# A change to a kernel

A Trainium2 kernel in raw Bass. Each change is traced through the code before it is run; then its result is given, and at the end why.

## The inputs

From the reference program:

~~~python
kernel_name = 'mk_dlrm_tower_d1_rec_r8_1dcc26'
~~~

The reference program's inputs, by name, type and shape:

~~~text
dense_ctx: float32 [512, 16]
ids: int32 [512, 32]
tbl_0: float32 [12500, 256]
tbl_1: float32 [1250, 256]
tbl_2: float32 [12500, 256]
tbl_3: float32 [1000, 256]
tbl_4: float32 [12500, 256]
tbl_5: float32 [1250, 256]
tbl_6: float32 [1250, 256]
tbl_7: float32 [1250, 256]
tbl_8: float32 [1250, 256]
tbl_9: float32 [12500, 256]
tbl_10: float32 [12500, 256]
tbl_11: float32 [1250, 256]
tbl_12: float32 [1000, 256]
tbl_13: float32 [1000, 256]
tbl_14: float32 [1250, 256]
tbl_15: float32 [1250, 256]
tbl_16: float32 [12500, 256]
tbl_17: float32 [12500, 256]
tbl_18: float32 [1250, 256]
tbl_19: float32 [1000, 256]
tbl_20: float32 [12500, 256]
tbl_21: float32 [1250, 256]
tbl_22: float32 [1250, 256]
tbl_23: float32 [1250, 256]
tbl_24: float32 [1000, 256]
tbl_25: float32 [1250, 256]
tbl_26: float32 [1250, 256]
tbl_27: float32 [1250, 256]
tbl_28: float32 [1000, 256]
tbl_29: float32 [1000, 256]
tbl_30: float32 [1000, 256]
tbl_31: float32 [1250, 256]
W_top1: float32 [512, 512]
b_top1: float32 [512]
W_top2: float32 [512, 256]
b_top2: float32 [256]
W_top3: float32 [256, 1]
~~~

## The kernel

This version passes the check below.

~~~python
from contextlib import ExitStack
import concourse.bass as bass
import numpy as np
from concourse import mybir
F32 = mybir.dt.float32
I32 = mybir.dt.int32
ALU = mybir.AluOpType
ACT = mybir.ActivationFunctionType
P = 128
B = 512
F = 32
D = 256
KD = D // P
CTX = 16
H1, H2 = 512, 256
KH1, KH2 = H1 // P, H2 // P
J = P // F
TILES = B // J
UNIT = 8
UNITS = TILES // UNIT
GRAM_PAIRS = TILES // 2
RING = 8
XT_RING = 8
S = F // 2
Q = 4
MM = S // Q
N = 128
WARM = 14
FIRST = 4
BATCHES = 4
BT = TILES // BATCHES
HOT = (1, 2)
LAST = BATCHES - 1
HOT_ROWS = (1000, 1000, 1000, 1250)
HF = len(HOT_ROWS)
HOT_FIELD = F - HF
CHUNKS = [-(-r // P) for r in HOT_ROWS]
CHUNK_AT = [sum(CHUNKS[:f]) for f in range(HF)]
MOST = max(CHUNKS)
def chunk_rows(f, c):
    return min(P, HOT_ROWS[f] - P * c)
A = 4
GATHERS = HOT_FIELD // A
PAIR = [p for b in range(BATCHES)
        for p in ([(b, v, i) for v in range(2) for i in range(GATHERS)] if b in HOT
                  else [(b, t) for t in range(BT // 2)])]
PAIRS = len(PAIR)
LAST_PAIR = PAIRS - 1
PLAIN = [p for p in range(PAIRS) if PAIR[p][0] not in HOT]
def gram_of(p):
    b, t = PAIR[p]
    return BT // 2 * b + t
def pairs_before(q):
    b, t = divmod(q, BT // 2)
    return PAIR.index((b, t // UNIT, GATHERS - 1) if b in HOT else (b, t)) + 1
GRAMS = []
for step in range(PAIRS):
    at = sum(map(len, GRAMS))
    due = [q for q in range(at, GRAM_PAIRS) if pairs_before(q) <= step]
    GRAMS.append(due[:2] if len(due) >= UNIT or (len(due) > 1 and PAIR[step][0] not in HOT) else due[:1])
STEP = {q: step for step in range(PAIRS) for q in GRAMS[step]}
ENDED = [[q // 4 for q in GRAMS[step] if q % 4 == 3] for step in range(PAIRS)]
TURN = []
for b in range(LAST):
    step = STEP[BT // 2 * b + BT // 2 - 1] + 2
    while max(map(len, GRAMS[step:step + 4])) > 1:
        step += 1
    TURN.append(step)
SHARE = 22
HOT_FROM = 6
def passes(step):
    layers = [{4: 16, 5: 4}.get(step - t, 10 if 0 <= step - t < 4 else 0) for t in TURN]
    return 4 + 8 * len(GRAMS[step]) + sum(layers)
HOT_LIST = [(HF * h + f, k, c) for h in range(len(HOT)) for f in range(HF) for k in range(KD) for c in range(CHUNKS[f])]
HOTS, at = [], 0
for step in range(PAIRS):
    many = max(0, (SHARE - passes(step)) // 2) if step >= HOT_FROM else 0
    HOTS.append(HOT_LIST[at:at + many])
    at += len(HOTS[-1])
HOT_BEGINS = {f: min(s for s in range(PAIRS) if any(x[0] == f for x in HOTS[s])) for f in range(HF * len(HOT))}
HOT_ENDS = {f: max(s for s in range(PAIRS) if any(x[0] == f for x in HOTS[s])) for f in range(HF * len(HOT))}
LAST_UNIT = UNITS - 1
CELLS = [(j, q) for j in range(J) for q in range(Q)]
DVE_CELLS, ACT_CELLS = CELLS[:9], CELLS[9:]
LAST_CELLS = [CELLS[:7], CELLS[7:13], CELLS[13:]]
LANE = np.arange(F)[:, None]
SLOT = np.arange(S)[None, :]
TAKES_UPPER = np.where(LANE < S, LANE >= SLOT, LANE - S < SLOT)
def samples(batch):
    return slice(batch * N, (batch + 1) * N)
def dlrm_tower(nc, table, ids, eye, takes_upper, ctx_t, w1z, w1c, b1, w2, b2, w3, y):
    with ExitStack() as stack:
        def sbuf(name, shape, dt=F32):
            return stack.enter_context(nc.sbuf_tensor(name, shape, dt))
        def psum(name, shape):
            return stack.enter_context(nc.psum_tensor(name, shape, F32))
        def sem(name):
            return stack.enter_context(nc.semaphore(name))
        ids_sb = sbuf("ids_sb", [P, B // J + 1], I32)
        row_number = sbuf("row_number", [P, B // J], I32)
        rows = sbuf("rows", [P, RING, D])
        identity = sbuf("identity", [P, P])
        b1_sb = sbuf("b1_sb", [P, KH1])
        b2_sb = sbuf("b2_sb", [P, KH2])
        w3_sb = sbuf("w3_sb", [P, KH2])
        upper_sb = sbuf("upper_sb", [P, UNIT, S], I32)
        row_number_t = sbuf("row_number_t", [P, len(HOT), F], I32)
        hot_number = sbuf("hot_number", [P, len(HOT), J, GATHERS], I32)
        ids_bc = sbuf("ids_bc", [P, J, HF, B // J + 1], I32)
        table_row = sbuf("table_row", [P, MOST], I32)
        hot_table = sbuf("hot_table", [P, sum(CHUNKS), D])
        one_hot = sbuf("one_hot", [P, 2, MOST, J, F])
        hot_xt = sbuf("hot_xt", [P, len(HOT), J, KD, F, F])
        xt = sbuf("xt", [P, XT_RING, 2, KD, P])
        slots = sbuf("slots", [P, 2, UNIT, F])
        z = sbuf("z", [P, MM, B])
        ctx_sb = sbuf("ctx_sb", [CTX, B])
        w1c_sb = sbuf("w1c_sb", [CTX, H1])
        w1z_sb = sbuf("w1z_sb", [P, MM, H1])
        w2_sb = sbuf("w2_sb", [P, KH1, H2])
        h1_sb = sbuf("h1_sb", [P, KH1, N])
        h2_sb = sbuf("h2_sb", [P, KH2, N])
        y_sb = sbuf("y_sb", [1, B])
        xt_ps = [psum(f"xt_ps{i}", [P, 2, KD, P]) for i in range(2)]
        gram_ps = [psum(f"gram_ps{i}", [P, UNIT, J, F]) for i in range(2)]
        mlp_ps = psum("mlp_ps", [P, 4, N])
        hot_ps = psum("hot_ps", [P, 2, J, KD, F])
        ids_loaded = sem("ids_loaded")
        identity_loaded = sem("identity_loaded")
        upper_loaded = sem("upper_loaded")
        ctx_loaded = sem("ctx_loaded")
        w1_loaded = sem("w1_loaded")
        b1_loaded = sem("b1_loaded")
        b2_loaded = sem("b2_loaded")
        w3_loaded = sem("w3_loaded")
        w2_loaded = sem("w2_loaded")
        ids_bc_loaded = sem("ids_bc_loaded")
        hot_loaded = [sem(f"hot_table{f}_loaded") for f in range(HF)]
        table_rows = sem("table_rows")
        one_hot_ready = sem("one_hot_ready")
        hot_done = sem("hot_fields_done")
        hot_copied = sem("hot_field_pairs_copied")
        turned = sem("row_numbers_turned")
        hot_numbered = sem("hot_numbered")
        numbered = sem("numbered")
        rows_landed = [sem(f"rows_landed{i}") for i in range(RING)]
        transposed = sem("pairs_transposed")
        xt_ready = [sem("xt_even_ready"), sem("xt_odd_ready")]
        last_xt_ready = [sem("xt_126_ready"), sem("xt_127_ready")]
        gram_ready = sem("gram_pairs_ready")
        blocks_ready = sem("blocks_ready")
        last_blocks_ready = sem("last_blocks_ready")
        slots_ready = sem("slots_ready")
        z_dve = sem("z_dve")
        z_act = sem("z_act")
        z_pool = sem("z_pool")
        h1_done = sem("h1_done")
        h1_ready = sem("h1_ready")
        h2_done = sem("h2_done")
        h2_ready = sem("h2_ready")
        y_done = sem("y_done")
        y_ready = sem("y_ready")
        y_stored = sem("y_stored")
        def h1_ps(batch, n):
            if batch == LAST and n < 2:
                return xt_ps[n][:, 0, 0, :]
            if batch == LAST:
                return gram_ps[0][:, UNIT // 2 * (n - 2)].rearrange("p j f -> p (j f)")
            return mlp_ps[:, n % 2, :]
        def tile_ps(n):
            return xt_ps[0][:, 0] if n == 2 * PAIRS - 1 else xt_ps[n // 2 % 2][:, n % 2]
        def product_ps(t):
            if t >= TILES - 2:
                return mlp_ps[:, t % 2, :]
            return gram_ps[t // UNIT % 2][:, t % UNIT].rearrange("p j f -> p (j f)")
        def h2_ps(batch, n):
            if batch == LAST and n == 1:
                return hot_ps[:, 0].rearrange("p j k f -> p (j k f)")[:, 0:N]
            return mlp_ps[:, 2 + n, :]
        def y_ps(batch):
            return mlp_ps[0:1, 0, :]
        def hot_place(pair):
            h, f = divmod(2 * pair, HF)
            return hot_xt[:, h, :, :, :, HOT_FIELD + f:HOT_FIELD + f + 2].rearrange("p j k s f -> p f (j k) s")
        block = stack.enter_context(nc.Block())
        @block.sync
        def _(sp):
            sp.dma_start(ids_sb[:], ids).then_inc(ids_loaded, 16)
            sp.dma_start(identity[:], eye).then_inc(identity_loaded, 16)
            def load_table(f):
                at = table.shape[0] - sum(HOT_ROWS[f:])
                full = HOT_ROWS[f] // P
                held = hot_table[:, CHUNK_AT[f]:CHUNK_AT[f + 1] if f + 1 < HF else sum(CHUNKS), :]
                sp.dma_start(held[:, 0:full, :], table[at:at + P * full, :].rearrange("(c p) d -> p c d", p=P)
                             ).then_inc(hot_loaded[f], 16)
                sp.dma_start(held[0:chunk_rows(f, full), full, :], table[at + P * full:at + HOT_ROWS[f], :]
                             ).then_inc(hot_loaded[f], 16)
            sp.wait_ge(transposed, 1)
            sp.dma_start(upper_sb[:], takes_upper).then_inc(upper_loaded, 16)
            sp.dma_start(ids_bc[:], ids.rearrange("(j f) t -> j f t", f=F)[None, :, HOT_FIELD:F, :]
                         .broadcast_to(ids_bc.shape)).then_inc(ids_bc_loaded, 16)
            load_table(0)
            sp.wait_ge(transposed, 3)
            load_table(1)
            sp.dma_start(ctx_sb[:], ctx_t).then_inc(ctx_loaded, 16)
            sp.dma_start(w1c_sb[:], w1c).then_inc(ctx_loaded, 16)
            sp.wait_ge(transposed, 6)
            load_table(2)
            sp.dma_start(w1z_sb[:], w1z).then_inc(w1_loaded, 16)
            sp.wait_ge(transposed, 9)
            load_table(3)
            sp.dma_start(b1_sb[:], b1).then_inc(b1_loaded, 16)
            sp.dma_start(w2_sb[:], w2.rearrange("(k p) n -> p k n", p=P)).then_inc(w2_loaded, 16)
            sp.dma_start(b2_sb[:], b2).then_inc(b2_loaded, 16)
            sp.dma_start(w3_sb[:], w3).then_inc(w3_loaded, 16)
            sp.wait_ge(y_ready, LAST + 1)
            sp.dma_start(y.rearrange("b o -> o b"), y_sb[:]).then_inc(y_stored, 16)
            sp.wait_ge(y_stored, 16)
        def spread(engine, copy, cells, done, u):
            engine.wait_ge(slots_ready, u + 1 if u < LAST_UNIT else u + 2)
            b, v = divmod(u, BT // UNIT)
            for j, q in cells:
                held = slots[F * j:F * j + F, u % 2, :, 0:S].rearrange("p g (m q) -> p m g q", q=Q)
                if b in HOT:
                    to = z[F * q:F * q + F, :, samples(b)].rearrange("p m (g j v) -> p m g j v", j=J, v=J)[:, :, :, j, v]
                else:
                    to = z[F * q:F * q + F].rearrange("p m (g j) -> p m g j", j=J)[:, :, UNIT * u:UNIT * (u + 1), j]
                last = copy(to, held[:, :, :, q])
            last.then_inc(done, 1)
        @block.gpsimd
        def _(pool):
            nc.gpsimd.iota(table_row[:], [[P, MOST]], base=0, channel_multiplier=1).then_inc(table_rows, 1)
            def gather(n, numbers):
                nc.gpsimd.indirect_dma_start(
                    rows[:, n % RING, :], None, table, bass.IndirectOffsetOnAxis(ap=numbers, axis=0),
                ).then_inc(rows_landed[n % RING], 16)
            for p in range(PAIRS):
                if p in (0, FIRST // 2):
                    pool.wait_ge(numbered, 1 if p == 0 else 2)
                if p >= RING // 2:
                    pool.wait_ge(transposed, p - RING // 2 + 1)
                b = PAIR[p][0]
                if b in HOT:
                    pool.wait_ge(hot_numbered, 1)
                for n in range(2):
                    if b in HOT:
                        v, i = PAIR[p][1:]
                        gather(2 * p + n, hot_number[:, HOT.index(b), 2 * v + n, i:i + 1])
                    else:
                        t = BT * b + 2 * PAIR[p][1] + n
                        gather(2 * p + n, row_number[:, t:t + 1])
            spread(pool, nc.gpsimd.tensor_copy, LAST_CELLS[2], z_pool, LAST_UNIT)
        def copy_pair(engine, copy, p):
            engine.wait_ge(transposed, p + 1)
            if PAIR[p][0] in HOT:
                b, v, i = PAIR[p]
                to = hot_xt[:, HOT.index(b), 2 * v:2 * v + 2, :, :, A * i:A * (i + 1)].rearrange("p j k s a -> p (j k) a s")
                held = xt_ps[p % 2][:].rearrange("p n k (a s) -> p (n k) a s", a=A)
                copy(to, held).then_inc(xt_ready[p % 2], 1)
                return
            place = PLAIN.index(p)
            if place >= XT_RING:
                engine.wait_ge(gram_ready, gram_of(PLAIN[place - XT_RING]) + 1)
            copy(xt[:, place % XT_RING], xt_ps[p % 2][:]).then_inc(xt_ready[p % 2], 1)
        LAST_PLACE = len(PLAIN) - 1
        def copy_last(engine, copy, i):
            engine.wait_ge(gram_ready, gram_of(PLAIN[LAST_PLACE - XT_RING]) + 1)
            engine.wait_ge(transposed, LAST_PAIR + 1 + i)
            copy(xt[:, LAST_PLACE % XT_RING, i], tile_ps(2 * LAST_PAIR + i)).then_inc(last_xt_ready[i], 1)
        def take_blocks(engine, copy, quadrants, u, tiles, pairs, done):
            engine.wait_ge(gram_ready, pairs)
            if u >= 2:
                engine.wait_ge(z_dve, u - 1)
                engine.wait_ge(z_act, u - 1)
            for j in quadrants:
                held = gram_ps[u % 2][F * j:F * j + F, tiles, j, :]
                if pairs == GRAM_PAIRS:
                    held = mlp_ps[F * j:F * j + F, 0:2, :].rearrange("p g (j f) -> p g j f", j=J)[:, :, j, :]
                last = copy(slots[F * j:F * j + F, u % 2, tiles, :], held)
            last.then_inc(done, 1)
        ALL, FIRST_SIX, LAST_TWO = slice(0, UNIT), slice(0, UNIT - 2), slice(UNIT - 2, UNIT)
        @block.vector
        def _(dve):
            def take_upper(u, tiles, taken, times):
                dve.wait_ge(upper_loaded, 16)
                dve.wait_ge(taken, times)
                nc.vector.copy_predicated(slots[:, u % 2, tiles, 0:S], upper_sb[:, tiles, :],
                                          slots[:, u % 2, tiles, S:F]).then_inc(slots_ready, 1)
            def relu2(batch, n):
                dve.wait_ge(b2_loaded, 16)
                dve.wait_ge(h2_done, batch * KH2 + (n + 1 if batch == LAST else KH2))
                nc.vector.tensor_scalar(h2_sb[:, n, 0:N], h2_ps(batch, n), b2_sb[:, n:n + 1], 0.0,
                                        ALU.add, ALU.max).then_inc(h2_ready, 1)
            def keep_y(batch):
                dve.wait_ge(y_done, batch + 1)
                nc.vector.tensor_copy(y_sb[0:1, samples(batch)], y_ps(batch)).then_inc(y_ready, 1)
            def unit(u):
                take_blocks(dve, nc.vector.tensor_copy, (0, 1), u, ALL, UNIT // 2 * (u + 1), blocks_ready)
                take_upper(u, ALL, blocks_ready, 2 * (u + 1))
                spread(dve, nc.vector.tensor_copy, DVE_CELLS, z_dve, u)
            dve.wait_ge(ids_loaded, 16)
            for tiles in (slice(0, FIRST), slice(FIRST, TILES)):
                some = ids_sb[:, tiles]
                nc.vector.tensor_tensor(row_number[:, tiles], some, ids_sb[:, TILES:TILES + 1].broadcast_to(some.shape),
                                        ALU.add).then_inc(numbered, 1)
            dve.wait_ge(numbered, 2)
            for h, b in enumerate(HOT):
                done = nc.vector.transpose(row_number_t[:, h, :], row_number[:, BT * b:BT * (b + 1)])
            done.then_inc(turned, 1)
            dve.wait_ge(turned, 1)
            for a in range(A):
                for j in range(J):
                    done = nc.vector.tensor_copy(hot_number[F * a:F * a + F, :, j, :],
                                                 row_number_t[F * j:F * j + F, :, a:HOT_FIELD:A])
            done.then_inc(hot_numbered, 1)
            def mark(field):
                h, f = divmod(field, HF)
                c = CHUNKS[f]
                if field == 0:
                    dve.wait_ge(ids_bc_loaded, 16)
                    dve.wait_ge(table_rows, 1)
                if field >= 2:
                    dve.wait_ge(hot_done, field - 1)
                to = one_hot[:, field % 2, 0:c]
                number = ids_bc[:, :, f, BT * HOT[h]:BT * (HOT[h] + 1)]
                nc.vector.tensor_tensor(to, number[:, None].broadcast_to(to.shape),
                                        table_row[:, 0:c, None, None].broadcast_to(to.shape),
                                        ALU.is_equal).then_inc(one_hot_ready, 1)
            for p in range(LAST_PAIR):
                if p % 2 == 0:
                    copy_pair(dve, nc.vector.tensor_copy, p)
                for u in ENDED[p]:
                    unit(u)
                for field in HOT_BEGINS:
                    if p == (HOT_ENDS[field - 2] + 1 if field >= 2 else HOT_FROM - 2):
                        mark(field)
                for batch in range(LAST):
                    if p == TURN[batch] + KH1:
                        for n in range(KH2):
                            relu2(batch, n)
                    if p == TURN[batch] + KH1 + 1:
                        keep_y(batch)
            copy_last(dve, nc.vector.tensor_copy, 0)
            take_blocks(dve, nc.vector.tensor_copy, (0, 1), LAST_UNIT, FIRST_SIX, GRAM_PAIRS - 1, blocks_ready)
            take_upper(LAST_UNIT, FIRST_SIX, blocks_ready, 2 * UNITS)
            take_blocks(dve, nc.vector.tensor_copy, (0, 1), LAST_UNIT, LAST_TWO, GRAM_PAIRS, last_blocks_ready)
            take_upper(LAST_UNIT, LAST_TWO, last_blocks_ready, 2)
            spread(dve, nc.vector.tensor_copy, LAST_CELLS[0], z_dve, LAST_UNIT)
            for n in range(KH2):
                relu2(LAST, n)
            keep_y(LAST)
        @block.scalar
        def _(act):
            def relu1(batch, n):
                act.wait_ge(b1_loaded, 16)
                act.wait_ge(h1_done, batch * KH1 + (n + 1))
                nc.scalar.activation(h1_sb[:, n, 0:N], h1_ps(batch, n), ACT.Relu,
                                     bias=b1_sb[:, n:n + 1]).then_inc(h1_ready, 1)
            def copy_hot(pair):
                act.wait_ge(hot_done, 2 * (pair + 1))
                nc.scalar.copy(hot_place(pair), hot_ps[:].rearrange("p f j k s -> p f (j k) s")).then_inc(hot_copied, 1)
            for p in range(LAST_PAIR):
                for pair in range(HF * len(HOT) // 2):
                    if p == HOT_ENDS[2 * pair + 1] + 1:
                        copy_hot(pair)
                for u in ENDED[p]:
                    take_blocks(act, nc.scalar.copy, (2, 3), u, ALL, UNIT // 2 * (u + 1), blocks_ready)
                if p % 2 == 1:
                    copy_pair(act, nc.scalar.copy, p)
                for u in ENDED[p - 1] if p else []:
                    spread(act, nc.scalar.copy, ACT_CELLS, z_act, u)
                for batch in range(LAST):
                    if TURN[batch] <= p < TURN[batch] + KH1:
                        relu1(batch, p - TURN[batch])
            take_blocks(act, nc.scalar.copy, (2, 3), LAST_UNIT, FIRST_SIX, GRAM_PAIRS - 1, blocks_ready)
            copy_last(act, nc.scalar.copy, 1)
            take_blocks(act, nc.scalar.copy, (2, 3), LAST_UNIT, LAST_TWO, GRAM_PAIRS, last_blocks_ready)
            spread(act, nc.scalar.copy, LAST_CELLS[1], z_act, LAST_UNIT)
            for n in range(KH1):
                relu1(LAST, n)
        @block.tensor
        def _(pe):
            def transpose(n):
                pe.wait_ge(rows_landed[n % RING], 16 * (n // RING + 1))
                for k in range(KD):
                    done = nc.tensor.transpose(tile_ps(n)[:, k, :], rows[:, n % RING, k * P:(k + 1) * P], identity[:])
                return done
            def transposes(p):
                if p >= 2:
                    pe.wait_ge(xt_ready[p % 2], p // 2)
                transpose(2 * p)
                transpose(2 * p + 1).then_inc(transposed, 1)
            def last_transposes():
                pe.wait_ge(xt_ready[1], LAST_PAIR // 2)
                transpose(2 * LAST_PAIR).then_inc(transposed, 1)
                pe.wait_ge(xt_ready[0], LAST_PAIR // 2 + 1)
                transpose(2 * LAST_PAIR + 1).then_inc(transposed, 1)
            def product(t):
                b, rest = divmod(t, BT)
                for k in range(KD):
                    if b in HOT:
                        v, g = divmod(rest, UNIT)
                        x = hot_xt[:, HOT.index(b), v, k, J * g:J * (g + 1), :].rearrange("p s f -> p (s f)")
                    else:
                        x = xt[:, PLAIN.index(PAIR.index((b, rest // 2))) % XT_RING, t % 2, k, :]
                    done = nc.tensor.matmul(product_ps(t), x, x, start=(k == 0), stop=(k == KD - 1))
                return done
            def hot(field, k, c):
                h, f = divmod(field, HF)
                if k == 0 and c == 0:
                    if h == 0:
                        pe.wait_ge(hot_loaded[f], 32)
                    pe.wait_ge(one_hot_ready, field + 1)
                    if field >= 2 and field % 2 == 0:
                        pe.wait_ge(hot_copied, field // 2)
                r = chunk_rows(f, c)
                done = nc.tensor.matmul(hot_ps[:, field % 2, :, k, :], hot_table[0:r, CHUNK_AT[f] + c, k * P:(k + 1) * P],
                                        one_hot[0:r, field % 2, c], start=(c == 0), stop=(c == CHUNKS[f] - 1))
                if k == KD - 1 and c == CHUNKS[f] - 1:
                    done.then_inc(hot_done, 1)
            def gram(q):
                u = q // 4
                last = pairs_before(q) - 1
                if q // (BT // 2) in HOT:
                    if q % UNIT == 0:
                        pe.wait_ge(xt_ready[0], last // 2 + 1)
                        pe.wait_ge(xt_ready[1], (last + 1) // 2)
                        pe.wait_ge(hot_copied, HF // 2 * (HOT.index(q // (BT // 2)) + 1))
                else:
                    pe.wait_ge(xt_ready[last % 2], last // 2 + 1)
                if q % 4 == 0 and u >= 2:
                    pe.wait_ge(blocks_ready, 2 * (u - 1))
                product(2 * q)
                product(2 * q + 1).then_inc(gram_ready, 1)
            def last_gram():
                pe.wait_ge(y_ready, LAST)
                pe.wait_ge(last_xt_ready[0], 1)
                product(TILES - 2)
                pe.wait_ge(last_xt_ready[1], 1)
                product(TILES - 1).then_inc(gram_ready, 1)
            def context(batch, n):
                pe.wait_ge(ctx_loaded, 32)
                if batch and n == 0:
                    pe.wait_ge(y_ready, batch)
                nc.tensor.matmul(h1_ps(batch, n), w1c_sb[:, n * P:(n + 1) * P], ctx_sb[:, samples(batch)],
                                 start=True, stop=False)
            def z_complete(batch):
                pe.wait_ge(w1_loaded, 16)
                pe.wait_ge(z_dve, BT // UNIT * (batch + 1))
                pe.wait_ge(z_act, BT // UNIT * (batch + 1))
                if batch == LAST:
                    pe.wait_ge(z_pool, 1)
            def layer1(batch, n):
                for m in range(MM):
                    done = nc.tensor.matmul(h1_ps(batch, n), w1z_sb[:, m, n * P:(n + 1) * P], z[:, m, samples(batch)],
                                            start=False, stop=(m == MM - 1))
                done.then_inc(h1_done, 1)
            def layer2(batch, n, chunks):
                pe.wait_ge(w2_loaded, 16)
                for k in chunks:
                    pe.wait_ge(h1_ready, batch * KH1 + (k + 1))
                    last = nc.tensor.matmul(h2_ps(batch, n), w2_sb[:, k, n * P:(n + 1) * P],
                                            h1_sb[:, k, 0:N], start=(k == 0), stop=(k == KH1 - 1))
                    if k == KH1 - 1:
                        last.then_inc(h2_done, 1)
            def layer3(batch):
                pe.wait_ge(w3_loaded, 16)
                for k in range(KH2):
                    pe.wait_ge(h2_ready, batch * KH2 + (k + 1 if batch == LAST else KH2))
                    last = nc.tensor.matmul(y_ps(batch), w3_sb[:, k:k + 1], h2_sb[:, k, 0:N], start=(k == 0),
                                            stop=(k == KH2 - 1))
                last.then_inc(y_done, 1)
            pe.wait_ge(identity_loaded, 16)
            for p in range(LAST_PAIR):
                transposes(p)
                for q in GRAMS[p]:
                    gram(q)
                for batch in range(LAST):
                    n = p - TURN[batch]
                    if 0 <= n < KH1:
                        if n == 0:
                            z_complete(batch)
                        if n:
                            pe.wait_ge(h1_ready, batch * KH1 + n)
                        context(batch, n)
                        layer1(batch, n)
                    if n == KH1:
                        pe.wait_ge(h1_ready, batch * KH1 + KH1)
                        for i in range(KH2):
                            layer2(batch, i, range(KH1))
                    if n == KH1 + 1:
                        layer3(batch)
                for field, k, c in HOTS[p]:
                    hot(field, k, c)
            gram(GRAM_PAIRS - 2)
            last_transposes()
            last_gram()
            pe.wait_ge(last_xt_ready[0], 1)
            pe.wait_ge(last_xt_ready[1], 1)
            pe.wait_ge(blocks_ready, 2 * LAST_UNIT)
            for n in range(KH1):
                context(LAST, n)
            for _ in range(WARM):
                nc.tensor.transpose(hot_ps[:, 1].rearrange("p j k f -> p (j k f)")[:, 0:N], identity[:], identity[:])
            z_complete(LAST)
            layer1(LAST, 0)
            for k in range(KH1):
                if k + 1 < KH1:
                    layer1(LAST, k + 1)
                for n in range(KH2):
                    layer2(LAST, n, [k])
            layer3(LAST)
def kernel(**inputs):
    import concourse.bacc as bacc
    from concourse.bass_utils import run_bass_kernel_spmd
    tables = [np.asarray(inputs[f"tbl_{f}"]) for f in range(F)]
    first_row = np.concatenate([[0], np.cumsum([t.shape[0] for t in tables])[:-1]]).astype(np.int32)
    w1 = np.asarray(inputs["W_top1"])
    pair_row = np.zeros((F, F), np.int64)
    pair_row[np.triu_indices(F, k=1)] = np.arange(F * (F - 1) // 2)
    w1z = np.zeros((P, MM, H1), w1.dtype)
    for lane in range(F):
        for slot in range(S):
            other = slot + S * int(TAKES_UPPER[lane, slot])
            if lane != other and not (lane >= S and other == lane - S):
                w1z[F * (slot % Q) + lane, slot // Q] = w1[pair_row[min(lane, other), max(lane, other)]]
    arrays = {
        "table": np.concatenate(tables),
        "ids": np.concatenate([np.asarray(inputs["ids"]).reshape(B // J, P).T, np.tile(first_row, J)[:, None]], axis=1),
        "eye": np.eye(P, dtype=np.float32),
        "takes_upper": np.repeat(np.tile(TAKES_UPPER.astype(np.int32), (J, 1))[:, None, :], UNIT, axis=1),
        "ctx_t": np.ascontiguousarray(np.asarray(inputs["dense_ctx"]).T),
        "w1z": w1z,
        "w1c": np.ascontiguousarray(w1[F * (F - 1) // 2:]),
        "b1": np.ascontiguousarray(np.asarray(inputs["b_top1"]).reshape(KH1, P).T),
        "w2": np.asarray(inputs["W_top2"]),
        "b2": np.ascontiguousarray(np.asarray(inputs["b_top2"]).reshape(KH2, P).T),
        "w3": np.ascontiguousarray(np.asarray(inputs["W_top3"]).reshape(KH2, P).T),
    }
    nc = bacc.Bacc("TRN2", target_bir_lowering=False, num_devices=1)
    drams = [nc.dram_tensor(f"in_{name}", a.shape, mybir.dt.from_np(a.dtype), kind="ExternalInput").ap()
             for name, a in arrays.items()]
    y = nc.dram_tensor("out_y", (B, 1), F32, kind="ExternalOutput").ap()
    dlrm_tower(nc, *drams, y)
    result = run_bass_kernel_spmd(nc, [{f"in_{name}": a for name, a in arrays.items()}], core_ids=[0])
    return result.results[0]["out_y"]
~~~

## The check

Each version is built for the chip and then run in the instruction-level simulator with its race detector on. The run must end, and the outputs must be finite and agree with the reference within bounds. A version can fail by a data race, a semaphore race, a deadlock, NaN or inf, wrong values, a read of memory that it has not written, or a refusal by the build. The simulator fills memory that was never written with NaN and refuses most reads of bytes that still belong to an earlier tile.

## Change 1, to the kernel above

~~~diff
--- before.py
+++ after.py
@@ -114,8 +114,8 @@
         xt = sbuf("xt", [P, XT_RING, 2, KD, P])
         slots = sbuf("slots", [P, 2, UNIT, F])
         z = sbuf("z", [P, MM, B])
-        ctx_sb = sbuf("ctx_sb", [CTX, B])
-        w1c_sb = sbuf("w1c_sb", [CTX, H1])
+        ctx_sb = sbuf("ctx_sb", [P, B])
+        w1c_sb = sbuf("w1c_sb", [P, H1])
         w1z_sb = sbuf("w1z_sb", [P, MM, H1])
         w2_sb = sbuf("w2_sb", [P, KH1, H2])
         h1_sb = sbuf("h1_sb", [P, KH1, N])
@@ -129,6 +129,7 @@
         identity_loaded = sem("identity_loaded")
         upper_loaded = sem("upper_loaded")
         ctx_loaded = sem("ctx_loaded")
+        ctx_cleared = sem("ctx_cleared")
         w1_loaded = sem("w1_loaded")
         b1_loaded = sem("b1_loaded")
         b2_loaded = sem("b2_loaded")
@@ -168,7 +169,9 @@
                 return gram_ps[0][:, UNIT // 2 * (n - 2)].rearrange("p j f -> p (j f)")
             return mlp_ps[:, n % 2, :]
         def tile_ps(n):
-            return xt_ps[0][:, 0] if n == 2 * PAIRS - 1 else xt_ps[n // 2 % 2][:, n % 2]
+            if n == 2 * PAIRS - 1:
+                return hot_ps[:, 0].rearrange("p j k f -> p (j k f)").rearrange("p (k s) -> p k s", k=KD)
+            return xt_ps[n // 2 % 2][:, n % 2]
         def product_ps(t):
             if t >= TILES - 2:
                 return mlp_ps[:, t % 2, :]
@@ -202,8 +205,9 @@
             load_table(0)
             sp.wait_ge(transposed, 3)
             load_table(1)
-            sp.dma_start(ctx_sb[:], ctx_t).then_inc(ctx_loaded, 16)
-            sp.dma_start(w1c_sb[:], w1c).then_inc(ctx_loaded, 16)
+            sp.wait_ge(ctx_cleared, 1)
+            sp.dma_start(ctx_sb[0:CTX, :], ctx_t).then_inc(ctx_loaded, 16)
+            sp.dma_start(w1c_sb[0:CTX, :], w1c).then_inc(ctx_loaded, 16)
             sp.wait_ge(transposed, 6)
             load_table(2)
             sp.dma_start(w1z_sb[:], w1z).then_inc(w1_loaded, 16)
@@ -249,6 +253,7 @@
                     else:
                         t = BT * b + 2 * PAIR[p][1] + n
                         gather(2 * p + n, row_number[:, t:t + 1])
+            spread(pool, nc.gpsimd.tensor_copy, CELLS, z_pool, LAST_UNIT - 1)
             spread(pool, nc.gpsimd.tensor_copy, LAST_CELLS[2], z_pool, LAST_UNIT)
         def copy_pair(engine, copy, p):
             engine.wait_ge(transposed, p + 1)
@@ -297,12 +302,15 @@
             def unit(u):
                 take_blocks(dve, nc.vector.tensor_copy, (0, 1), u, ALL, UNIT // 2 * (u + 1), blocks_ready)
                 take_upper(u, ALL, blocks_ready, 2 * (u + 1))
-                spread(dve, nc.vector.tensor_copy, DVE_CELLS, z_dve, u)
+                if u < LAST_UNIT - 1:
+                    spread(dve, nc.vector.tensor_copy, DVE_CELLS, z_dve, u)
             dve.wait_ge(ids_loaded, 16)
             for tiles in (slice(0, FIRST), slice(FIRST, TILES)):
                 some = ids_sb[:, tiles]
                 nc.vector.tensor_tensor(row_number[:, tiles], some, ids_sb[:, TILES:TILES + 1].broadcast_to(some.shape),
                                         ALU.add).then_inc(numbered, 1)
+            nc.vector.memset(ctx_sb[:], 0.0)
+            nc.vector.memset(w1c_sb[:], 0.0).then_inc(ctx_cleared, 1)
             dve.wait_ge(numbered, 2)
             for h, b in enumerate(HOT):
                 done = nc.vector.transpose(row_number_t[:, h, :], row_number[:, BT * b:BT * (b + 1)])
@@ -340,7 +348,7 @@
                             relu2(batch, n)
                     if p == TURN[batch] + KH1 + 1:
                         keep_y(batch)
-            copy_last(dve, nc.vector.tensor_copy, 0)
+            copy_last(dve, nc.vector.tensor_copy, 1)
             take_blocks(dve, nc.vector.tensor_copy, (0, 1), LAST_UNIT, FIRST_SIX, GRAM_PAIRS - 1, blocks_ready)
             take_upper(LAST_UNIT, FIRST_SIX, blocks_ready, 2 * UNITS)
             take_blocks(dve, nc.vector.tensor_copy, (0, 1), LAST_UNIT, LAST_TWO, GRAM_PAIRS, last_blocks_ready)
@@ -368,12 +376,13 @@
                 if p % 2 == 1:
                     copy_pair(act, nc.scalar.copy, p)
                 for u in ENDED[p - 1] if p else []:
-                    spread(act, nc.scalar.copy, ACT_CELLS, z_act, u)
+                    if u < LAST_UNIT - 1:
+                        spread(act, nc.scalar.copy, ACT_CELLS, z_act, u)
                 for batch in range(LAST):
                     if TURN[batch] <= p < TURN[batch] + KH1:
                         relu1(batch, p - TURN[batch])
+            copy_last(act, nc.scalar.copy, 0)
             take_blocks(act, nc.scalar.copy, (2, 3), LAST_UNIT, FIRST_SIX, GRAM_PAIRS - 1, blocks_ready)
-            copy_last(act, nc.scalar.copy, 1)
             take_blocks(act, nc.scalar.copy, (2, 3), LAST_UNIT, LAST_TWO, GRAM_PAIRS, last_blocks_ready)
             spread(act, nc.scalar.copy, LAST_CELLS[1], z_act, LAST_UNIT)
             for n in range(KH1):
@@ -393,7 +402,7 @@
             def last_transposes():
                 pe.wait_ge(xt_ready[1], LAST_PAIR // 2)
                 transpose(2 * LAST_PAIR).then_inc(transposed, 1)
-                pe.wait_ge(xt_ready[0], LAST_PAIR // 2 + 1)
+                pe.wait_ge(hot_copied, HF * len(HOT) // 2)
                 transpose(2 * LAST_PAIR + 1).then_inc(transposed, 1)
             def product(t):
                 b, rest = divmod(t, BT)
@@ -446,10 +455,11 @@
                                  start=True, stop=False)
             def z_complete(batch):
                 pe.wait_ge(w1_loaded, 16)
-                pe.wait_ge(z_dve, BT // UNIT * (batch + 1))
-                pe.wait_ge(z_act, BT // UNIT * (batch + 1))
+                units = BT // UNIT * (batch + 1) - (batch == LAST)
+                pe.wait_ge(z_dve, units)
+                pe.wait_ge(z_act, units)
                 if batch == LAST:
-                    pe.wait_ge(z_pool, 1)
+                    pe.wait_ge(z_pool, 2)
             def layer1(batch, n):
                 for m in range(MM):
                     done = nc.tensor.matmul(h1_ps(batch, n), w1z_sb[:, m, n * P:(n + 1) * P], z[:, m, samples(batch)],
@@ -473,6 +483,8 @@
             pe.wait_ge(identity_loaded, 16)
             for p in range(LAST_PAIR):
                 transposes(p)
+                if p == LAST_PAIR - 1:
+                    last_transposes()
                 for q in GRAMS[p]:
                     gram(q)
                 for batch in range(LAST):
@@ -493,7 +505,6 @@
                 for field, k, c in HOTS[p]:
                     hot(field, k, c)
             gram(GRAM_PAIRS - 2)
-            last_transposes()
             last_gram()
             pe.wait_ge(last_xt_ready[0], 1)
             pe.wait_ge(last_xt_ready[1], 1)
~~~

### Trace

1. The hunks, in order.
- `ctx_sb` and `w1c_sb` grow from 16 to 128 partitions; bytes per partition are unchanged.
- A new semaphore `ctx_cleared` is declared.
- `tile_ps` of the last tile (n = 2·PAIRS − 1) moves from `xt_ps[0][:, 0]` to `hot_ps[:, 0]`, shape [P, 2, 128].
- SP waits `ctx_cleared >= 1`, then loads rows `0:CTX` of both tensors.
- Pool gains a spread of unit 14, all 16 `CELLS`, on `z_pool`.
- DVE drops its spread of unit 14.
- DVE gains two memsets; only the second increments `ctx_cleared`.
- DVE's `copy_last` takes i = 1.
- ACT drops its spread of unit 14, and `copy_last(act, …, 0)` moves ahead of the FIRST_SIX `take_blocks`.
- The second last transpose waits on `hot_copied >= 4` in place of `xt_ready[0]`.
- `z_complete(LAST)` waits 15, 15 and 2.
- `last_transposes()` moves into step p = LAST_PAIR − 1, ahead of that step's grams.

2. Constants. TILES = 128, UNITS = 16, LAST_UNIT = 15, BT = 32, GRAM_PAIRS = 64, GATHERS = 28 // 4 = 7. PAIR has 16 + 14 + 14 + 16 = 60 entries, so LAST_PAIR = 59 and the last tiles are n = 118 and 119. PLAIN has 32 places and LAST_PLACE = 31. The loop runs p = 0..58, then `gram(62)` and `last_gram` (gram 63) follow, so grams 0..61 are issued in the loop. Unit 14 ends with gram 59.

3. The memsets and the SP loads. Is the memset of `ctx_sb` ordered before `dma_start(ctx_sb[0:CTX, :], ctx_t)`? The increment rides on the next DVE instruction, the `w1c_sb` memset. The Trainium skill ("PSUM — Partial Sum Buffer") gives the VectorE queue as strict FIFO and an engine-attached increment as firing at that instruction's completion. It does not state that the earlier memset's writes have landed by then. This is a possible report, and it would be a data race. The wait has one incrementer and DVE reaches it with only `ids_loaded` in front, so no cycle forms. The matmul in `context` now contracts over 128 rows; rows 16..127 are zero on both sides, and `ctx_loaded >= 32` follows both loads, so the sum keeps its value.

4. The last tile in `hot_ps[:, 0]`. `hot_ps` holds 2·4·2·32 = 512 fp32, one bank; half 0 is 256 values, matching [2, 128]. The earlier readers are `copy_hot(0..3)`, each adding 1 to `hot_copied`, and `pe.wait_ge(hot_copied, 4)` covers the last. The hot matmuls end before batch 2's grams, since `gram` waits `hot_copied >= 4` there as well. DVE reads the tile in `copy_last(dve, …, 1)` after `transposed >= 61`: 59 pairs give 59, tile 118 gives 60, tile 119 gives 61. The later writers, the WARM transposes and `h2_ps(LAST, 1)`, come after `pe.wait_ge(last_xt_ready[1], 1)`. Both sides of the access are fenced.

5. Tile 118 in `xt_ps[1][:, 0]`. PE waits `xt_ready[1] >= 29`, the copies of odd pairs 1..57. ACT issues `copy_pair(57)` at step 57, needing `transposed >= 58` and the gram of place 29 − 8 = 21, an early batch 3 gram. Moving `last_transposes` ahead of GRAMS[58] therefore waits on nothing issued later on PE. Rows 118 and 119 need gathers of p = 59, which wait `transposed >= 56`; Pool issues them before its spreads. ACT's read waits `transposed >= 60`.

6. The removed wait `xt_ready[0] >= 30`. It guarded `xt_ps[0]` against DVE's copy of pair 58, and tile 119 no longer lands there. The next writer of `xt_ps[0]` is `h1_ps(LAST, 0)`; before it, `gram(62)` has last = 58 and waits `xt_ready[0] >= 30`. That line still protects the bank.

7. The spread of unit 14 on Pool. It waits `slots_ready >= 15`, which is `take_upper(14)`, the fifteenth increment. It reads `slots[…, 0, :, 0:S]` and writes `z`, both SBUF, with partition starts at multiples of 32, as in the existing Pool spread. Slot half 0 has no later writer, because unit 15 uses half 1. The 16 cells cover what DVE_CELLS and ACT_CELLS covered. Unit 15 then waits `slots_ready >= 17` (15 plus two).

8. The counts in `z_complete(LAST)`. DVE spreads units 0..13 and then unit 15, so `z_dve` ends at 15; ACT does the same. `units` = 16 − 1 = 15 is reached exactly at the unit 15 spread. `z_pool` ends at 2. Batches 0..2 wait 4, 8 and 12, as before. The totals agree for this wait.

9. The other readers of `z_dve` and `z_act`. `take_blocks` has `engine.wait_ge(z_dve, u - 1)` and the same for `z_act`. For u = 14 it needs 13 (unit 12 spread done, half 0 free). For u = 15 it needs 14, meaning units 0..13; unit 13 is the previous user of half 1. Both counts reach 14 from unit 13 alone, which is still spread on DVE and ACT: ACT does so at the step after gram 55, inside the loop. No wait stands at a value that only the dropped spread produced.

10. The waits that left with the dropped spreads. ACT's spread of unit 14 carried `slots_ready >= 15`, ordering ACT's later work after DVE's `take_upper(14)`. ACT's unit 15 `take_blocks` writes half 1, and `take_upper(14)` touches half 0, so they are disjoint. DVE's own spread carried a self-wait on the same value; its next writes also go to half 1. The `gram_ps[0]` reuse by `h1_ps(LAST, 2..3)` waits `blocks_ready >= 30`, which counts both engines' unit 14 copies, unchanged.

11. PSUM banks across engines at the tail. ACT reads `xt_ps[1]` (tile 118) while PE writes `hot_ps` (tile 119): different banks. DVE reads `xt_ps[0]` for pair 58, then `hot_ps`. `context(LAST, 1)` writes `xt_ps[1]` after `last_xt_ready[0] >= 1`. The `xt` slot 31 % 8 = 7 is rewritten after `gram_ready >= gram_of(PLAIN[23]) + 1` = 56 on both engines. ACT's order is now `copy_last(0)`, then FIRST_SIX on `gram_ready >= 63`; `gram(62)` needs neither, so nothing circles.

12. Same-engine neighbours in `z`. Pool's unit 14 and unit 15 copies write different columns (g = 112..119 against 120..127) and read only what DVE wrote. The matmuls of batch 3 read unit 14 columns after `z_pool >= 2`, which follows both Pool spreads in the count, each ending in its own increment.

13. Weighing. No count is unreachable, no bank is shared unguarded, and the values are preserved. The riskiest new access is the load into `ctx_sb[0:CTX, :]` after a memset without its own increment; the line that closes it is `sp.wait_ge(ctx_cleared, 1)` on the following memset of the FIFO DVE queue, the same last-instruction signalling that `spread` and `take_blocks` use. Next is tile 119 in `hot_ps`, closed by `hot_copied >= 4` and `last_xt_ready[1] >= 1`. The forecast is a pass, with a data race on `ctx_sb` as the leading alternative.

Verdict before the run: it passes the check (chance of passing: 80 in 100).

### Result

The version failed with a data race.

~~~text
RaceCondition: Serialization hazard (Pool instruction with Q7 core 2 reading SBUF partitions 32-47 then Pool instruction with Q7 core 0 reading SBUF partitions 32-47): the earlier instruction completes at semaphore $124 >= 240 and engine Pool has only waited for $124 >= 224 when the current instruction issues; two Q7 cores both reading, or both writing, the same 16 SBUF partitions at the same time can corrupt data and hang the Pool engine (seen on trn2 hardware). Make the Pool engine wait for the earlier instruction's completion before it issues the current one.
Earlier instruction:
I-510 :  PL DMACopy out=[dt.float32@rows_set+512:[[2048, 128], [1, 256]]] in=[dt.float32@in_table_set:[[256, 128000], [1, 256]], dt.int32@row_number_set+122:[[128, 128], [1, 1]], R[Pool_last_index_508]] queue=qPoolDynamic mode=Copy oob_is_err=True cce_op=AluOpType.bypass single_packet=False ant_dge_precooked=False  update:S[rows_landed2]+=16
Current instruction:
I-533 :  PL TensorCopy out=[dt.float32@z_set+449:[[2048, 32], [512, 4], [4, 8]]] in=[dt.float32@slots_set+16384:[[512, 32], [4, 4], [32, 8]]] 
~~~

## Trying a fix

The message pairs gather I-510, indexed by `row_number` column 122, with Pool copy I-533. Column 122 is 96 + 2·13, so p = 44 + 13 = 57 and n = 114; `rows_landed[2]` reaches 16·15 = 240 there. Pool's known 224 belongs to n = 106. The gather's core 2 reads partitions 32-47; the copy from `slots[32:64]` uses core 0 there. The added unit 14 spread waits only `slots_ready >= 15`, which comes through gram 59 and pair 55, not the last gathers. The unit 15 spread was covered through gram 63. A repair must order every outstanding gather before the first Pool copy. All eight ring semaphores end at 16·120/8 = 240, so waiting on them once before that spread also covers n = 115..119 and the second spread, without depending on PE.

~~~diff
--- before.py
+++ after.py
@@ -254,4 +254,6 @@
                         t = BT * b + 2 * PAIR[p][1] + n
                         gather(2 * p + n, row_number[:, t:t + 1])
+            for landed in rows_landed:
+                pool.wait_ge(landed, 16 * (2 * PAIRS // RING))
             spread(pool, nc.gpsimd.tensor_copy, CELLS, z_pool, LAST_UNIT - 1)
             spread(pool, nc.gpsimd.tensor_copy, LAST_CELLS[2], z_pool, LAST_UNIT)
~~~

Each ring semaphore receives 15 gathers of 16, so 240 is its final value and all its gathers are already issued when Pool waits: no cycle and no late increment. The 16 copies each start at a quadrant and use cores 0 and 1 alike, so they should not conflict among themselves. What remains is a fault the first one hid, in the `ctx_sb` memset or tile 119 in `hot_ps`; both look fenced, so a pass is likely. Chance of passing: 86 in 100.

The patched version passed the check.

The run confirms that waiting for the gathers removes the reported hazard; the patched version was not run on a chip. It cures the fault and keeps the unit 14 spread on Pool. It gives up overlap between that spread and the last gathers. "Order every outstanding gather before the first Pool copy" asks too much: the four j = 0 copies read from partition 0, so the waits could stand before the fifth.

## Why change 1 failed

Two Q7 cores must not both read, or both write, the same 16 SBUF partitions at once; the message states that rule, and the Trainium skill ("GPSIMD Engine Reference") adds that consecutive Pool instructions are no barrier between cores. Before the change, Pool's only spread waited `slots_ready >= 17`, which follows the last gram and so every landed row. The hazard is real on trn2: it can corrupt data and hang the Pool engine. This kernel on a chip: not run.

The trace in hindsight. Step 7 accepted the new Pool spread with "as in the existing Pool spread", assuming that spread's safety carried over. Step 5 noted of the last gathers "Pool issues them before its spreads" and left it at issue order. Step 12, "Same-engine neighbours in `z`", compared only the two spreads and never the gathers directly above. The code showed it: Pool's last wait in the gather loop is `transposed >= 56`, `row_number[:, t:t + 1]` starts at partition 0, and `slots[F * j:F * j + F, …]` starts at 32 for j = 1.

Step 12's "read only what DVE wrote" is also false: ScalarE fills quadrants 2 and 3 of `slots`, ordered through `blocks_ready` and, for the last two tiles, `last_blocks_ready`. The `ctx_sb` memset suspected in steps 3 and 13 stands unchanged in the patched version; it was not reported, and on a chip it is not run.

To carry over. When a Pool compute instruction is added or moved earlier behind other Pool instructions, such as indirect gathers, compare the start partitions of the SBUF operands that the cores read, and of those that they write. Where different Q7 cores both read, or both write, the same 16 partitions, check that Pool's waits cover the completion of each such earlier instruction.
